# A change to a kernel

A Trainium2 kernel in Tile. Each change is traced through the code before it is run; then its result is given, and at the end why.

## The inputs

From the reference program:

~~~python
kernel_name = 'mk_macaron_d1_jaxref_r4_5a853a'
_drawn_inputs = setup_inputs
def setup_inputs(seed: int=0):
    np.random.seed(seed)
    _w = jnp.asarray
    def _L0_attn_setup():
        import jax, jax.numpy as jnp
        import numpy as np
        B, S, D, H = (2, 512, 256, 16)
        HD = D // H
        key = jax.random.key(seed)
        ks = jax.random.split(key, 5)
        return {'x': jax.random.normal(ks[0], (B, S, D), dtype=jnp.float32), 'qkv_w': jax.random.normal(ks[1], (3 * D, D), dtype=jnp.float32) * (1.0 / np.sqrt(D)), 'qkv_b': jax.random.normal(ks[2], (3 * D,), dtype=jnp.float32) * 0.02, 'proj_w': jax.random.normal(ks[3], (D, D), dtype=jnp.float32) * (1.0 / np.sqrt(D)), 'proj_b': jax.random.normal(ks[4], (D,), dtype=jnp.float32) * 0.02}
    _L0_attn_in = _L0_attn_setup()
    def _L0_ffn_setup():
        import jax, jax.numpy as jnp
        import numpy as np
        TOP_K = 4
        CAP_FACTOR = 4
        def swiglu(x, w1, w2, w3):
            return jax.nn.silu(x @ w1) * (x @ w3) @ w2
        key = jax.random.key(seed)
        ks = jax.random.split(key, 8)
        B, S, D, H, E = (2, 512, 256, 128, 32)
        Hs = 2 * H
        sd = lambda *sh: 1.0 / np.sqrt(sh[-2])
        x = jax.random.normal(ks[0], (B, S, D), dtype=jnp.float32)
        Wg = jax.random.normal(ks[1], (D, E), dtype=jnp.float32) * (1.0 / np.sqrt(D))
        W1 = jax.random.normal(ks[2], (E, D, H), dtype=jnp.float32) * (1.0 / np.sqrt(D))
        W3 = jax.random.normal(ks[3], (E, D, H), dtype=jnp.float32) * (1.0 / np.sqrt(D))
        W2 = jax.random.normal(ks[4], (E, H, D), dtype=jnp.float32) * (1.0 / np.sqrt(H))
        Ws1 = jax.random.normal(ks[5], (D, Hs), dtype=jnp.float32) * (1.0 / np.sqrt(D))
        Ws3 = jax.random.normal(ks[6], (D, Hs), dtype=jnp.float32) * (1.0 / np.sqrt(D))
        Ws2 = jax.random.normal(ks[7], (Hs, D), dtype=jnp.float32) * (1.0 / np.sqrt(Hs))
        return {'x': x, 'Wg': Wg, 'W1': W1, 'W2': W2, 'W3': W3, 'Ws1': Ws1, 'Ws2': Ws2, 'Ws3': Ws3}
    _L0_ffn_in = _L0_ffn_setup()
    _d = {'L0_attn_x': _L0_attn_in['x'], 'L0_attn_qkv_w': _L0_attn_in['qkv_w'], 'L0_attn_qkv_b': _L0_attn_in['qkv_b'], 'L0_attn_proj_w': _L0_attn_in['proj_w'], 'L0_attn_proj_b': _L0_attn_in['proj_b'], 'L0_ffn_Wg': _L0_ffn_in['Wg'], 'L0_ffn_W1': _L0_ffn_in['W1'], 'L0_ffn_W2': _L0_ffn_in['W2'], 'L0_ffn_W3': _L0_ffn_in['W3'], 'L0_ffn_Ws1': _L0_ffn_in['Ws1'], 'L0_ffn_Ws2': _L0_ffn_in['Ws2'], 'L0_ffn_Ws3': _L0_ffn_in['Ws3']}
    _x0 = _d['L0_attn_x']
    _d['L0_attn_x'] = jax.random.normal(jax.random.fold_in(jax.random.key(seed), 1), (1, 4096, 256), dtype=_x0.dtype)
    del _x0
    return _d
def setup_inputs(seed=0):
    import zlib
    import numpy as np
    out = dict(_drawn_inputs(seed))
    spreads = {}
    factors = {'L0_attn_proj_b': 3.162}
    for name, (base, spread) in spreads.items():
        noise = np.random.default_rng([zlib.crc32(name.encode()), seed]).standard_normal(out[name].shape)
        drawn = base * np.exp(spread * noise) if base else spread * noise
        out[name] = jnp.asarray(drawn.astype(out[name].dtype))
    for name, factor in factors.items():
        out[name] = (out[name] * factor).astype(out[name].dtype)
    return out
~~~

## The kernel

This version passes the check below. Parts that the changes do not touch are left out, as marked.

~~~python
from contextlib import ExitStack
import concourse.bass as bass
import concourse.tile as tile
from concourse import mybir
from concourse._compat import with_exitstack
from concourse.bass_isa import ReduceOp
from concourse.masks import make_identity, make_upper_triangular
F32 = mybir.dt.float32
I32 = mybir.dt.int32
U32 = mybir.dt.uint32
AF = mybir.ActivationFunctionType
ALU = mybir.AluOpType
AX = mybir.AxisListType
PSUM = bass.MemoryType.PSUM
DRAM = bass.MemoryType.DRAM
P = 128
T = 4096
D = 256
NT = T // P
NC = D // P
EPS = 1e-5
NH = 16
HD = 16
HP = 32
NG = NH * HP // P
HG = NH // NG
HV = HD + 1
QB = 512
QT = QB // P
NQB = T // QB
SCALE = 0.25
SAFE = 60.0
E = 32
K = 4
H = 128
HS = 256
CAP = 4 * T * K // E
S0 = 512
LOW = 256
BO = 128
NOV = 24
NOVMAX = 112
NSLOT = E * S0 + NOVMAX * BO
CLEARED = E * S0 + NOV * BO
LATER = (3, 4, 5, 6)
PIECES = 24
RW = D + 2 * K
KR = K + 1
BIG = float(1 << 20)
ORDERED = {getattr(mybir.EngineType, n) for n in ("PE", "Activation", "DVE", "SP")}
@with_exitstack
def kernel_body(
    ctx: ExitStack,
    tc: tile.TileContext,
    x: bass.AP,
    wqkv: bass.AP,
    bqk: bass.AP,
    bv: bass.AP,
    wproj: bass.AP,
    bproj: bass.AP,
    wg: bass.AP,
    wexp: bass.AP,
    ws13: bass.AP,
    ws2: bass.AP,
    out: bass.AP,
):
    nc = tc.nc
    const = ctx.enter_context(tc.tile_pool(name="const", bufs=1))
    dram = ctx.enter_context(tc.tile_pool(name="dram", bufs=1, space=DRAM))
    x_in = x.rearrange("b (t p) d -> p (b t) d", p=P)
    x_out = out.rearrange("b (t p) d -> p (b t) d", p=P)
    xgs = [dram.tile([NSLOT + P, RW], F32, name=f"xg{i}") for i in range(2)]
    ys = dram.tile([NSLOT + T * KR, D], F32, name="ys")
    by_token = ys[NSLOT:, :].rearrange("(t p k) d -> p t k d", p=P, k=KR)
    x1 = dram.tile([T, D], F32, name="x1")
    x1_at = x1[:].rearrange("(t p) d -> p t d", p=P)
    xTd = dram.tile([len(LATER), P, NC * QB], F32, name="xTd")
    qd = dram.tile([NQB, NG // 2, 2 * HG, HV, QB], F32, name="qd")
    ident = const.tile([P, P], F32, name="ident")
    make_identity(nc, ident[:])
    before = const.tile([P, P], F32, name="before")
    make_upper_triangular(nc, before[:], val=1.0, diag=False)
    ones = const.tile([P, P], F32, name="ones")
    nc.gpsimd.memset(ones[:], 1.0)
    def iota(name, shape, pattern, base, step):
        t = const.tile(shape, F32, name=name)
        nc.gpsimd.iota(
            t[:], pattern, base=base, channel_multiplier=step, allow_small_or_imprecise_dtypes=True
        )
        return t
# ... lines 91 to 95 left out
    first = const.tile([P, E], F32, name="first")
    nc.vector.tensor_scalar(first[:], iota_e[:], float(S0), None, ALU.mult)
    zeros = const.tile([P, RW], F32, name="zeros")
    nc.vector.memset(zeros[:], 0.0)
    wg_sb = const.tile([P, NC, E], F32, name="wg_sb")
    nc.scalar.dma_start(wg_sb[:], wg.rearrange("(c p) e -> p c e", p=P))
    ws13_sb = const.tile([P, NC, 2 * HS], F32, name="ws13_sb")
    nc.scalar.dma_start(ws13_sb[:], ws13.rearrange("(c p) h -> p c h", p=P))
    ws2_sb = const.tile([P, HS // P, D], F32, name="ws2_sb")
    nc.scalar.dma_start(ws2_sb[:], ws2.rearrange("(c p) d -> p c d", p=P))
    wproj_sb = const.tile([P, NG // 2, D], F32, name="wproj_sb")
# ... lines 107 to 113 left out
    bqk_sb = const.tile([P, 2 * NG], F32, name="bqk_sb")
    nc.scalar.dma_start(bqk_sb[:], bqk)
    def normalize(pool, xt, xn, n, on_act=False):
        mv = pool.tile([P, n, 2], F32, tag="mv", name="mv")
        for i in range(n):
            st = pool.tile([P, 6], F32, tag="st", name="st")
            nc.vector.bn_stats(st[:], xt[:, i, :])
            nc.vector.bn_aggr(mv[:, i, :], st[:])
        ve = pool.tile([P, n], F32, tag="ve", name="ve")
        nc.vector.tensor_scalar(ve[:], mv[:, :, 1], EPS, None, ALU.add)
        r = pool.tile([P, n], F32, tag="r", name="r")
        r2 = pool.tile([P, n], F32, tag="r2", name="r2")
        nc.vector.tensor_scalar(
            r2[:].bitcast(I32), ve[:].bitcast(I32), 1, None, ALU.arith_shift_right
        )
        nc.vector.tensor_scalar(
            r[:].bitcast(I32), r2[:].bitcast(I32), -1.0, float(0x5F3759DF), ALU.mult, ALU.add
        )
        for _ in range(3):
            nc.vector.scalar_tensor_tensor(r2[:], r[:], -0.5, r[:], ALU.mult, ALU.mult)
            nc.vector.tensor_mul(r2[:], r2[:], ve[:])
            nc.vector.scalar_tensor_tensor(r[:], r2[:], 1.5, r[:], ALU.add, ALU.mult)
        yield
        if on_act:
            nc.vector.scalar_tensor_tensor(r2[:], mv[:, :, 0], -1.0, r[:], ALU.mult, ALU.mult)
        for i in range(n):
            if on_act:
                nc.scalar.activation(
                    xn[i], xt[:, i, :], AF.Identity, bias=r2[:, i : i + 1], scale=r[:, i : i + 1]
                )
            else:
                nc.vector.tensor_scalar(
                    xn[i], xt[:, i, :], mv[:, i, 0:1], r[:, i : i + 1], ALU.subtract, ALU.mult
                )
    def turned(pm, xn, n, xT, copy):
        for c in range(NC):
            for i0 in range(0, n, QT):
                tp = pm.tile([P, QB], F32, tag="m", name="tp")
                for i in range(QT):
                    nc.tensor.transpose(
                        tp[:, i * P : (i + 1) * P], xn[i0 + i][:, c * P : (c + 1) * P], ident[:]
                    )
                copy(xT[:, c, i0 * P : (i0 + QT) * P], tp[:])
                yield
    class Layer:
        def __init__(self, index, keep, n, copy):
            self.index, self.n, self.copy = index, n, copy
            self.xg = xgs[index]
            self.nch = NT // n
            self.wk = keep.tile([P, NT, K], F32, name=f"wk{index}")
            self.sidx = keep.tile([P, NT, K], I32, name=f"sidx{index}")
            for name, m in (("count", E), ("held", E), ("total", 1), ("shift", E)):
                t = keep.tile([P, m], F32, name=f"{name}{index}")
                nc.vector.memset(t[:], 0.0)
                setattr(self, name, t)
            self.given = keep.tile([P, 3, self.nch, E], F32, name=f"given{index}")
        def route(self, ch, xt, pool, pm):
            n, t0 = self.n, ch * self.n
            count, held, total, shift = self.count, self.held, self.total, self.shift
            chunk = slice(t0, t0 + n)
            shape = [P, n, E]
            def tile(shape, name, dtype=F32, bufs=1):
                return pool.tile(shape, dtype, tag=name, name=name, bufs=bufs)
            def over_e(a):
                return a.unsqueeze(2).to_broadcast(shape)
            def over_t(a):
                return a.unsqueeze(1).to_broadcast(shape)
            xr = tile([P, n, RW], "xr", bufs=3 if self.index == 0 else 2)
            xT = tile([P, NC, n * P], "xT", bufs=self.nch if self.index == 0 else 1)
            self.xT = xT
            rows = [xr[:, i, 0:D] for i in range(n)]
            yield from normalize(pool, xt, rows, n, on_act=self.index == 0)
            yield
            yield from turned(pm, rows, n, xT, self.copy)
            lg = pm.tile([P, n, E], F32, tag="m", name="lg")
            for t in range(n):
# ... lines 190 to 201 left out
            nc.scalar.activation(sc[:], sc[:], AF.Exp)
            yield
            den = tile([P, n], "den_e")
            nc.vector.tensor_reduce(den[:], sc[:], AX.X, ALU.add)
            nc.vector.reciprocal(den[:], den[:])
            nc.vector.tensor_tensor(sc[:], sc[:], over_e(den[:]), ALU.mult)
            top = tile([P, n, 8], "top")
            idx = tile([P, n, 8], "idx", U32)
            for t in range(n):
                nc.vector.max(top[:, t, :], sc[:, t, :])
                nc.vector.max_index(idx[:, t, :], top[:, t, :], sc[:, t, :])
            nc.vector.tensor_scalar(
                xr[:, :, D + K :], iota_y[:, :n, :], float(t0 * P * KR), None, ALU.add
            )
            idxf = xr[:, :, D : D + K]
            nc.vector.tensor_copy(idxf, idx[:, :, 0:K])
            yield
            hot = [tile(shape, f"hot{k}") for k in range(K)]
            mask = tile(shape, "mask")
# ... lines 221 to 226 left out
            nc.vector.tensor_add(mask[:], mask[:], hot[3][:])
            yield
            pos_ps = pm.tile([P, 2, n, E], F32, tag="m", name="pos_ps")
            for i, lhs in ((0, ones), (1, before)):
# ... lines 231 to 243 left out
            nc.vector.tensor_add(pos[:], cum[:, 0:n, :], pos_ps[:, 1])
            yield
            need = tile([P, E], "need")
            nc.vector.tensor_scalar(need[:], count[:], float(BO - 1 - S0), 0.0, ALU.add, ALU.max)
            needi = tile([P, E], "needi", I32)
            nc.vector.tensor_copy(needi[:], need[:])
            nc.vector.tensor_scalar(
# ... lines 251 to 270 left out
            over = tile(shape, "over")
            nc.vector.tensor_scalar(over[:], pos[:], float(CAP), BIG, ALU.is_ge, ALU.mult)
            nc.vector.tensor_tensor(over[:], over[:], over_t(first[:]), ALU.add)
            step = tile(shape, "step")
            nc.vector.scalar_tensor_tensor(
                step[:], pos[:], float(S0), over_t(behind[:]), ALU.is_ge, ALU.mult
            )
            nc.vector.tensor_add(over[:], over[:], step[:])
            nc.vector.tensor_tensor(step[:], pos[:], over_t(full[:]), ALU.is_ge)
            nc.vector.tensor_tensor(step[:], step[:], over_t(anew[:]), ALU.mult)
            nc.vector.tensor_add(over[:], over[:], step[:])
            nc.vector.tensor_add(pos[:], pos[:], over[:])
            nc.vector.tensor_scalar(full[:], number, 0.0, None, ALU.is_gt)
            nc.vector.tensor_mul(full[:], full[:], anew[:])
            nc.vector.tensor_add(shift[:], shift[:], full[:])
            nc.vector.tensor_copy(held[:], need[:])
            yield
            slot = tile([P, n, K], "slot")
            for k in range(K):
                nc.vector.tensor_mul(hot[k][:], hot[k][:], pos[:])
                nc.vector.tensor_reduce(slot[:, :, k], hot[k][:], AX.X, ALU.add)
            beyond = tile([P, n, K], "beyond")
            nc.vector.tensor_scalar(beyond[:], slot[:], BIG, -BIG, ALU.is_ge, ALU.mult)
            nc.vector.tensor_add(self.sidx[:, chunk, :], slot[:], beyond[:])
            nc.vector.tensor_scalar(beyond[:], slot[:], BIG, 0.5, ALU.is_lt, ALU.mult)
            nc.vector.tensor_mul(self.wk[:, chunk, :], top[:, :, 0:K], beyond[:])
            group = f"scatter{self.index}"
            for t in range(n):
                for k in range(K):
                    ins = nc.gpsimd.indirect_dma_start(
                        out=self.xg[:],
                        out_offset=bass.IndirectOffsetOnAxis(
                            ap=self.sidx[:, t0 + t, k : k + 1], axis=0
                        ),
                        in_=xr[:, t, :],
                        in_offset=None,
                    ).ins
                    tc.declare_no_dep(ins, group=group, reason="rows of their own")
                    tc.add_to_no_dep_group(group, ins)
            yield
        def shared(self, ch, xt, xT, pool, pm):
            nh = HS // P
            for i0 in range(0, self.n, QT):
                hT = pool.tile([P, nh, QB], F32, tag="shT", name="shT")
                for hc in range(nh):
                    u = pool.tile([P, QB], F32, tag="u", name="u")
                    for j in range(2):
                        ps = pm.tile([P, QB], F32, tag="m", name="sh_ps")
                        h0 = j * HS + hc * P
                        for c in range(NC):
                            nc.tensor.matmul(
                                ps[:],
                                ws13_sb[:, c, h0 : h0 + P],
                                xT[:, c, i0 * P : (i0 + QT) * P],
                                start=(c == 0),
                                stop=(c == NC - 1),
                            )
                        if j == 0:
                            th = pool.tile([P, QB], F32, tag="th", name="th")
                            nc.scalar.activation(th[:], ps[:], AF.Tanh, scale=0.5)
                            nc.vector.scalar_tensor_tensor(
                                u[:], th[:], 1.0, ps[:], ALU.add, ALU.mult
                            )
                        else:
                            nc.vector.tensor_mul(hT[:, hc, :], u[:], ps[:])
                        yield
                for i in range(0, QT, 2):
                    o = pm.tile([P, 2, D], F32, tag="m", name="so")
                    for j in range(2):
                        for hc in range(nh):
                            nc.tensor.matmul(
                                o[:, j, :],
                                hT[:, hc, (i + j) * P : (i + j + 1) * P],
                                ws2_sb[:, hc, :],
                                start=(hc == 0),
                                stop=(hc == nh - 1),
                            )
                    t = i0 + i
                    nc.vector.scalar_tensor_tensor(
                        xt[:, t : t + 2, :], o[:], 0.25, xt[:, t : t + 2, :], ALU.mult, ALU.add
                    )
                    yield
            t0 = ch * self.n
            nc.sync.dma_start(by_token[:, t0 : t0 + self.n, K, :], xt[:])
        def shared_half(self, xt, xT, t0, pool, pm, bufs=3):
            nh = HS // P
            made = []
            for hc in range(nh):
                pair = []
                for j in range(2):
                    ps = pm.tile([P, QB], F32, tag="m", name="sh_ps")
# ... lines 362 to 371 left out
                th = pool.tile([P, QB], F32, tag="th", name="th", bufs=2 * bufs - 2)
                nc.scalar.activation(th[:], pair[0][:], AF.Tanh, scale=0.5)
                made.append((th, *pair))
            yield
            hT = pool.tile([P, nh, QB], F32, tag="shT", name="shT", bufs=bufs)
            for hc, (th, h1, h3) in enumerate(made):
                u = pool.tile([P, QB], F32, tag="u", name="u")
                nc.vector.scalar_tensor_tensor(u[:], th[:], 1.0, h1[:], ALU.add, ALU.mult)
                nc.vector.tensor_mul(hT[:, hc, :], u[:], h3[:])
            yield
            for i in range(0, QT, 2):
                o = pm.tile([P, 2, D], F32, tag="m", name="so")
# ... lines 384 to 393 left out
                nc.vector.scalar_tensor_tensor(part, o[:], 0.25, part, ALU.mult, ALU.add)
            nc.sync.dma_start(by_token[:, t0 : t0 + QT, K, :], xt)
            yield
        def low(self, pool):
            least = pool.tile([P, 1], F32, name="least", bufs=1)
            nc.vector.tensor_reduce(least[:], self.count[:], AX.X, ALU.min)
            flag = pool.tile([P, 1], I32, name="low", bufs=1)
            nc.vector.tensor_scalar(flag[:], least[:], float(LOW), None, ALU.is_lt)
            return flag
        def clear_low(self, pool):
            n = LOW // P
            shape = [P, E, n]
            at = pool.tile(shape, F32, name="at", bufs=1)
            nc.gpsimd.iota(
                at[:],
                [[0, E], [P, n]],
                base=0,
# ... lines 411 to 413 left out
            row = pool.tile(shape, F32, name="low_row", bufs=1)
# ... lines 415 to 421 left out
            count = self.count[:].unsqueeze(2).to_broadcast(shape)
            nc.vector.tensor_tensor(at[:], at[:], count, ALU.is_lt)
            nc.vector.tensor_scalar(at[:], at[:], float(NSLOT), None, ALU.mult)
            nc.vector.tensor_add(row[:], row[:], at[:])
            away = pool.tile([P, 1], F32, name="low_away", bufs=1)
            nc.vector.tensor_scalar(away[:], iota_p[:], float(NSLOT), None, ALU.add)
            rowi = pool.tile([P, E * n], I32, name="low_rowi", bufs=1)
# ... lines 429 to 431 left out
            for i in range(E * n):
                nc.gpsimd.indirect_dma_start(
                    out=self.xg[:],
                    out_offset=bass.IndirectOffsetOnAxis(ap=rowi[:, i : i + 1], axis=0),
                    in_=zeros[:],
                    in_offset=None,
                )
        def experts(self, low=None):
            if low is not None:
                few = nc.values_load(low[0:1, 0:1], min_val=0, max_val=1)
                with tc.If(few > 0), tc.tile_pool(name="low", bufs=1) as pool:
                    self.clear_low(pool)
            with (
                tc.tile_pool(name=f"expert{self.index}", bufs=3, reuse_waits="tile") as pool,
                tc.tile_pool(name=f"ps_t{self.index}", bufs=2, space=PSUM) as ps_t,
                tc.tile_pool(name=f"ps_h{self.index}", bufs=4, space=PSUM) as ps_h,
                tc.tile_pool(name=f"ps_o{self.index}", bufs=2, space=PSUM) as ps_o,
# ... lines 449 to 462 left out
        def share_out(self, pool, pm, scratch):
            def tile(n, name, dtype=F32, pool=pool):
                name = f"{name}_{self.index}"
                return pool.tile([P, n], dtype, tag=name, name=name, bufs=1)
            self.wrow = tile(NOVMAX, "wrow", I32)
            self.eb = tile(NOVMAX, "eb")
            self.more = tile(1, "more", I32)
            nc.vector.tensor_scalar(self.more[:], self.total[:], float(NOV), None, ALU.is_gt)
            whole = tile(1, "whole", I32, scratch)
            nc.vector.tensor_copy(whole[:], iota_p[:])
            nc.vector.tensor_scalar(
# ... lines 474 to 482 left out
            for h in range(self.nch // nch):
                columns = tile(3, f"columns{h}")
                for i in range(3):
                    tp = pm.tile([P, P], F32, tag="m", name="given_ps")
# ... lines 487 to 493 left out
                nc.vector.tensor_scalar(member[:], iota_b[:], columns[:, 0:1], None, ALU.is_ge)
                nc.vector.tensor_scalar(inside[:], iota_b[:], end[:], None, ALU.is_lt)
                nc.vector.tensor_mul(member[:], member[:], inside[:])
                halves.append((member, columns))
            ps = pm.tile([P, NOVMAX], F32, tag="m", name="eb_ps")
# ... lines 499 to 511 left out
        def clear_rest(self, pool, ps_t, halves):
            nch = P // E
            taken = pool.tile([P, nch, E], F32, tag="taken", name="taken", bufs=1)
# ... lines 515 to 521 left out
            tp = ps_t.tile([P, P], F32, tag="tp", name="taken_ps")
            nc.tensor.transpose(tp[:], taken[:].rearrange("p c e -> p (c e)"), ident[:])
            ps = ps_t.tile([P, NOVMAX], F32, tag="tp", name="limit_ps")
            for h, (member, columns) in enumerate(halves):
                limit = pool.tile([P, 1], F32, tag="limit", name="limit", bufs=1)
# ... lines 527 to 534 left out
            full = pool.tile([P, NOVMAX], F32, tag="full", name="full", bufs=1)
            nc.vector.tensor_scalar(full[:], iota_b[:], float(BO), iota_p[:], ALU.mult, ALU.add)
            row = pool.tile([P, NOVMAX], F32, tag="row", name="row", bufs=1)
            nc.vector.tensor_scalar(row[:], full[:], float(E * S0), None, ALU.add)
            nc.vector.tensor_tensor(full[:], full[:], ps[:], ALU.is_lt)
            nc.vector.tensor_scalar(full[:], full[:], float(NSLOT), None, ALU.mult)
            nc.vector.tensor_add(row[:], row[:], full[:])
            away = pool.tile([P, 1], F32, tag="away", name="away", bufs=1)
            nc.vector.tensor_scalar(away[:], iota_p[:], float(NSLOT), None, ALU.add)
            rowi = pool.tile([P, NOVMAX], I32, tag="rowi", name="rowi", bufs=1)
            nc.vector.tensor_scalar(rowi[:], row[:], away[:], None, ALU.min)
            for b in range(NOV, NOVMAX):
                nc.gpsimd.indirect_dma_start(
                    out=self.xg[:],
                    out_offset=bass.IndirectOffsetOnAxis(ap=rowi[:, b : b + 1], axis=0),
                    in_=zeros[:],
                    in_offset=None,
# ... lines 552 to 554 left out
            def weights(i):
                if i < len(blocks):
                    made.append(self.load_weights(*blocks[i], pool))
            def rows(i):
                if i < len(blocks):
                    made[i].update(self.load_rows(*blocks[i], pool))
# ... lines 561 to 574 left out
        def load_weights(self, kind, i, pool):
            tag = "w" if kind == "expert" else "wb"
            w = pool.tile([P, 2 * NC * H + D], F32, tag=tag, name=tag, bufs=4)
            if kind == "expert":
                nc.sync.dma_start(w[:], wexp[i * P : (i + 1) * P, :])
            else:
                nc.gpsimd.indirect_dma_start(
                    out=w[:],
                    out_offset=None,
                    in_=wexp,
                    in_offset=bass.IndirectOffsetOnAxis(ap=self.wrow[:, i : i + 1], axis=0),
                )
            return {"w": w}
        def load_rows(self, kind, i, pool):
            if kind == "expert":
                n, r, e = S0 // P, i * S0, float(i)
            else:
                n, r, e = 1, E * S0 + i * BO, self.eb[:, i : i + 1]
            tag = "xb" if n > 1 else "xbb"
            xb = pool.tile([P, n, RW], F32, tag=tag, name=tag)
            parts = n if kind == "expert" and i == 0 else 1
            rows = self.xg[r : r + n * P, :].rearrange("(p i) d -> p i d", p=P)
            for a in range(0, n, n // parts):
# ... lines 598 to 600 left out
        def turn(self, b, pool, ps_t):
            n, xb = b["n"], b["xb"]
            xT = pool.tile([P, NC, S0], F32, tag="xT", name="xT", bufs=2)
            for c in range(NC):
                tp = ps_t.tile([P, S0], F32, tag="tp", name="xbt_ps")
# ... lines 606 to 609 left out
                if c % 2:
                    nc.vector.tensor_copy(xT[:, c, : n * P], tp[:, : n * P])
                else:
                    nc.scalar.copy(xT[:, c, : n * P], tp[:, : n * P])
            pair = pool.tile([P, S0 // P, K], F32, tag="pair", name="pair")
# ... lines 615 to 617 left out
            to = pool.tile([P, S0 // P], F32, tag="to", name="to")
            nc.vector.tensor_reduce(to[:, :n], pair[:, :n], AX.X, ALU.add)
            toi = pool.tile([P, S0 // P], I32, tag="toi", name="toi", bufs=12)
            slot = iota_s[:] if n > 1 else iota_p[:]
            nc.vector.scalar_tensor_tensor(
                toi[:, :n], slot, float(b["r"]), to[:, :n], ALU.add, ALU.max
            )
            b["xT"], b["toi"] = xT, toi
        def first_half(self, b, pool, ps_h):
            w, xT, n = b["w"], b["xT"], b["n"]
            h = []
            for j in range(2):
                ps = ps_h.tile([P, S0], F32, tag="h", name="h")
# ... lines 631 to 639 left out
            s1 = pool.tile([P, S0], F32, tag="s1", name="s1", bufs=2)
            nc.scalar.activation(s1[:, : n * P], h[0][:, : n * P], AF.Silu)
            hT = pool.tile([P, S0], F32, tag="hT", name="hT", bufs=2)
            nc.vector.tensor_mul(hT[:, : n * P], s1[:, : n * P], h[1][:, : n * P])
            b["hT"] = hT
        def second_half(self, b, pool, ps_o):
            w2, hT, n = b["w"][:, 2 * NC * H :], b["hT"], b["n"]
            yb = pool.tile([P, S0 // P, D], F32, tag="yb", name="yb", bufs=6)
            group = f"send{self.index}"
            for i0 in range(0, n, 2):
                m = min(2, n - i0)
                o = ps_o.tile([P, 2, D], F32, tag="o", name="o")
# ... lines 652 to 655 left out
                if i0 % 4:
                    nc.scalar.copy(yb[:, i0 : i0 + m, :], o[:, :m, :])
                else:
                    nc.vector.tensor_copy(yb[:, i0 : i0 + m, :], o[:, :m, :])
            for i in range(n):
                ins = nc.gpsimd.indirect_dma_start(
                    out=ys[:],
                    out_offset=bass.IndirectOffsetOnAxis(ap=b["toi"][:, i : i + 1], axis=0),
                    in_=yb[:, i, :],
                    in_offset=None,
# ... lines 666 to 668 left out
        def finished(self, pool, t, xt):
            y = pool.tile([P, KR, D], F32, tag="y", name="y")
            nc.sync.dma_start(y[:], by_token[:, t, :, :])
            self.add_up(y, t, xt)
        def add_up(self, y, t, xt):
            for k in range(K):
                nc.vector.scalar_tensor_tensor(
                    xt,
                    y[:, k, :],
                    self.wk[:, t, k : k + 1],
                    y[:, K, :] if k == 0 else xt,
                    ALU.mult,
                    ALU.add,
                )
    def first_front(layer, keep):
        n = layer.n
        with (
            tc.tile_pool(name="front", bufs=2) as pool,
            tc.tile_pool(name="ps_f", bufs=8, space=PSUM) as pm,
            tc.manual_schedule(engines=ORDERED),
        ):
            rows = 8
            zero = pool.tile([P, rows * RW], F32, name="zero", bufs=1)
            nc.vector.memset(zero[:], 0.0)
            nch = layer.nch
            xts = [
                pool.tile([P, n, D], F32, tag="x", name="xt", bufs=nch) for _ in range(nch)
            ]
            def load(ch, m):
                for i in range(0, n, m):
                    t = ch * n + i
                    nc.sync.dma_start(xts[ch][:, i : i + m, :], x_in[:, t : t + m, :])
# ... lines 701 to 716 left out
            )
            routes = [layer.route(ch, xts[ch], pool, pm) for ch in range(nch)]
            xTs = []
            def go_on(ch, pieces):
                for _ in range(pieces):
                    next(routes[ch])
            turns = NC * n // QT
            def norm(ch):
                go_on(ch, 2)
                xTs.append(layer.xT)
            def halves():
                for h in range(NT // QT):
                    ch, i = divmod(h, n // QT)
                    yield layer.shared_half(
                        xts[ch][:, i * QT : (i + 1) * QT, :],
                        xTs[ch][:, :, i * QB : (i + 1) * QB],
                        h * QT,
                        pool,
                        pm,
                    )
            half = halves()
            late = []
            def finish():
                while late:
                    next(late.pop(0))
            norm(0)
            go_on(0, turns)
            norm(1)
            for ch in range(nch):
# ... lines 746 to 749 left out
                go_on(ch, 2)
                one, two = (next(half), next(half)) if ch > 0 else (iter(()), iter(()))
                next(one, None)
                go_on(ch, 3)
                next(one, None)
                next(two, None)
                if ch + 2 < nch:
                    norm(ch + 2)
                next(one, None)
                next(two, None)
                if ch > 0:
                    late.append(two)
            flag = layer.low(keep)
            layer.share_out(keep, pm, pool)
            for it in half:
                next(it)
                next(it)
                finish()
                late.append(it)
            finish()
        return flag
    def projections(layer, side):
        keep, kT, v = side
        norm = keep.tile([P, 2, NQB], F32, name="norm")
        sums = keep.tile([P, NC, NQB], F32, name="sums")
        with (
            tc.tile_pool(name="proj", bufs=2, reuse_waits="tile") as pool,
            tc.tile_pool(name="ps_p", bufs=8, space=PSUM) as pm,
            tc.manual_schedule(engines=ORDERED),
        ):
            wqk_sb = pool.tile([P, NC, 2, NG // 2, P], F32, name="wqk_sb", bufs=1)
# ... lines 781 to 791 left out
            bias_sb = pool.tile([P, 2, NG // 2], F32, name="bias_sb", bufs=1)
            swapped = pool.tile([P, 2 * NG], F32, name="swapped", bufs=1)
# ... lines 794 to 799 left out
            high_half = pool.tile([P, 1], F32, name="high_half", bufs=1)
# ... lines 801 to 805 left out
            one_row = pool.tile([P, 1], F32, name="one_row", bufs=1)
            nc.vector.tensor_scalar(one_row[:], behind[:], SCALE, None, ALU.mult)
            wv_sb = pool.tile([P, NC, NH, HD], F32, name="wv_sb", bufs=1)
# ... lines 809 to 815 left out
            bv_sb = pool.tile([1, NH, HD], F32, name="bv_sb", bufs=1)
            nc.scalar.dma_start(bv_sb[:], bv.rearrange("o (h r) -> o h r", r=HP)[:, :, :HD])
            bproj_sb = pool.tile([P, D], F32, name="bproj_sb", bufs=1)
            nc.scalar.dma_start(bproj_sb[:], bproj.to_broadcast([P, D]))
            nc.vector.memset(v[:, :, :, HD : HD + 1], 1.0)
            def fetch(t):
                y = pool.tile([P, KR, D], F32, tag="y", name="y", bufs=6)
                nc.sync.dma_start(y[:], by_token[:, t, :, :])
                return y
            ys_of = {}
            def begin(c):
                xt = pool.tile([P, QT, D], F32, tag="x", name="xt")
# ... lines 828 to 831 left out
                xn = pool.tile([P, QT, D], F32, tag="xn", name="xn")
                rows = [xn[:, i, :] for i in range(QT)]
                for _ in normalize(pool, xt, rows, QT):
                    pass
                nc.gpsimd.tensor_tensor(
                    xt[:], xt[:], bproj_sb[:].unsqueeze(1).to_broadcast([P, QT, D]), ALU.add
# ... lines 838 to 840 left out
            def queries_or_keys(c, i, xT):
# ... lines 842 to 850 left out
                part = pool.tile([P, NG // 2, QB], F32, tag="q", name="q", bufs=3)
                for h in range(NG // 2):
                    ps = pm.tile([P, QB], F32, tag="m", name="qk_ps")
# ... lines 854 to 865 left out
                    sq = pool.tile([P, QB], F32, tag="sq", name="sq", bufs=NG)
# ... lines 867 to 876 left out
            def norms(c, i, squares):
                ps = pm.tile([P, QB], F32, tag="m", name="sq_ps")
                for h in range(NG // 2):
                    nc.tensor.matmul(
                        ps[h * 2 * HP : (h + 1) * 2 * HP, :],
                        of_half,
                        squares[h][:],
                        start=True,
                        stop=True,
                    )
                nc.vector.tensor_reduce(norm[:, i, c : c + 1], ps[:], AX.X, ALU.max)
            def values(c, xT):
                for t in range(0, QT, 2):
                    ps = pm.tile([P, 2, D], F32, tag="m", name="v_ps")
                    for a in range(2):
# ... lines 892 to 898 left out
                        for cc in range(NC):
# ... lines 900 to 905 left out
                            )
                    t0 = c * QT + t
                    nc.scalar.copy(
                        v[:, t0 : t0 + 2, :, 0:HD],
                        ps[:].rearrange("p a (h r) -> p a h r", r=HD),
                    )
# ... lines 912 to 914 left out
            for c in range(NQB):
                xT = pool.tile([P, NC, QB], F32, tag="xT", name="xT")
                sums_of = iter([sums[:, cc, c : c + 1] for cc in range(NC)])
                for _ in turned(
# ... lines 919 to 922 left out
                    lambda out, ps: nc.scalar.activation(
                        out, ps, AF.Identity, accum_out=next(sums_of)
                    ),
                ):
                    pass
                q2 = queries_or_keys(c, 0, xT)
                if c + 1 < NQB:
# ... lines 930 to 935 left out
            most = small.tile([P, 3], F32, name="most")
            nc.vector.tensor_reduce(most[:, 0:2], norm[:], AX.X, ALU.max)
            mean_in = small.tile([P, NC], F32, name="mean_in")
            nc.vector.tensor_reduce(mean_in[:], sums[:], AX.X, ALU.add)
            nc.vector.tensor_scalar(mean_in[:], mean_in[:], 1.0 / T, None, ALU.mult)
            ps = pm.tile([P, NG // 2], F32, tag="m", name="kmean_ps")
# ... lines 942 to 950 left out
            mean = small.tile([P, NG // 2], F32, name="mean")
            nc.vector.tensor_add(mean[:], ps[:], bias_sb[:, 1, :])
            nc.vector.tensor_mul(mean[:], mean[:], mean[:])
            ps = pm.tile([P, 1], F32, tag="m", name="mean_ps")
# ... lines 955 to 963 left out
            bound = small.tile([P, 2], F32, name="bound")
# ... lines 965 to 968 left out
            top = small.tile([P, 2], F32, name="top")
            nc.gpsimd.partition_all_reduce(top[:], bound[:], P, ReduceOp.max)
            shift = small.tile([P, 1], F32, name="shift")
            nc.vector.tensor_scalar(shift[:], top[:, 0:1], -1.0, SAFE, ALU.mult, ALU.add)
            nc.vector.tensor_scalar(shift[:], shift[:], 0.0, -4 * SAFE, ALU.min, ALU.max)
            low = small.tile([P, 1], F32, name="low")
            nc.vector.tensor_sub(low[:], shift[:], top[:, 1:2])
            within = small.tile([P, 1], F32, name="within")
            nc.vector.tensor_scalar(within[:], low[:], -SAFE, None, ALU.is_ge)
            flag = small.tile([P, 1], I32, name="flag")
# ... lines 979 to 982 left out
    def read_queries(q, b, g):
        for j in range(HG):
            nc.sync.dma_start(q[j * HP : j * HP + HV, :], qd[b, g // 2, 2 * j + g % 2])
    def take_maxima(kT):
        with (
            tc.tile_pool(name="maxima", bufs=2, reuse_waits="tile") as pool,
            tc.tile_pool(name="ps_x", bufs=3, space=PSUM) as ps_x,
        ):
            for b in range(NQB):
                for g in range(NG):
                    q = pool.tile([P, QB], F32, tag="q", name="q")
                    nc.vector.memset(q[:], 0.0)
                    read_queries(q, b, g)
                    most = pool.tile([P, QB], F32, tag="most", name="most")
                    for t in range(QT):
                        neg = pool.tile([P, P], F32, tag="neg", name="neg")
                        nc.gpsimd.memset(neg[:], 0.0)
                        for j in range(HG):
                            rows = slice(j * HP, (j + 1) * HP)
                            part = pool.tile([P, NQB // 2], F32, tag="part", name="part")
                            for i in range(NQB // 2):
                                ps = ps_x.tile([P, 2, QB], F32, tag="s", name="max_ps")
# ... lines 1005 to 1020 left out
                        tp = ps_x.tile([P, P], F32, tag="m", name="neg_ps", bufs=1)
# ... lines 1022 to 1029 left out
    class Banks:
        RING = 6
        def __init__(self, pool):
            self.all = pool.tile([P, self.RING + 2, QB], F32, name="banks")
            self.next = 0
            self.turn = 0
            self.over = False
            self.lent = 0
        def acc(self):
            return self.all[:, self.RING + self.turn, :]
        def other(self):
            return self.RING + 1 - self.turn
        def tile(self, shape, dtype, tag, name):
            self.lent = 1
            if self.over:
                self.next = (self.next + 1) % (self.RING + 2)
            bank = self.all[:, self.next if self.over else self.other(), :]
            n = 1
            for m in shape[1:]:
                n *= m
            names = "abcd"[: len(shape) - 1]
            sizes = dict(zip(names, shape[1:]))
            return bank[:, :n].rearrange(f"p ({' '.join(names)}) -> p {' '.join(names)}", **sizes)
        def scores(self):
            n = HG
            banks, runs = [], []
            if not self.lent:
                banks.append(self.other())
                runs.append([0])
                n -= 1
            self.lent = max(0, self.lent - 1)
            ring = [(self.next + i) % self.RING for i in range(n)]
            self.next = (self.next + n) % self.RING
            for i, k in enumerate(ring):
                banks.append(k)
                if i >= 2 and len(runs[-1]) == 1 and k == ring[i - 1] + 1:
                    runs[-1].append(len(banks) - 1)
                else:
                    runs.append([len(banks) - 1])
            return banks, runs
    def attention(layer, kT, v, shift, keep):
# ... lines 1071 to 1073 left out
        with (
            tc.tile_pool(name="attend", bufs=2, reuse_waits="tile") as pool,
            tc.tile_pool(name="ps_a", bufs=1, space=PSUM) as ps_a,
            tc.manual_schedule(engines=ORDERED),
        ):
            pm = Banks(ps_a)
            nc.vector.memset(pm.all[:, Banks.RING :, :], 0.0)
            q_tiles = [pool.tile([P, QB], F32, name=f"q{i}", bufs=1) for i in range(3)]
            for q in q_tiles:
                nc.vector.memset(q[:], 0.0)
            def load_queries(b, g):
                q = q_tiles[(b * NG + g) % 3]
                read_queries(q, b, g)
                qs[b, g] = q
            def shift_queries(b, g):
                q = qs[b, g]
                nc.vector.tensor_scalar(q[:], q[:], shift[:], None, ALU.add)
            def load_x(b):
                xs[b] = pool.tile([P, QT, D], F32, tag="x", name="xq")
                nc.sync.dma_start(xs[b][:], x1_at[:, b * QT : (b + 1) * QT, :])
            def scores(b, g, t):
                banks, runs = pm.scores()
                q = qs[b, g]
                for j in range(HG):
                    rows = slice(j * HP, (j + 1) * HP)
                    nc.tensor.matmul(
                        pm.all[:, banks[j], :],
                        kT[rows, g, t * P : (t + 1) * P],
                        q[rows, :],
                        start=True,
                        stop=True,
                    )
                ex = pool.tile([P, HG, QB], F32, tag="ex", name="ex", bufs=3)
                for run in runs:
                    i, k, n = run[0], banks[run[0]], len(run)
                    nc.scalar.activation(
                        ex[:, i : i + n, :], pm.all[:, k : k + n, :], AF.Exp, scale=SCALE
                    )
                return ex
# ... lines 1113 to 1128 left out
            def divide(n, b, g, acc):
                o = pool.tile([P, QB], F32, tag="o", name="o")
                nc.vector.tensor_copy(o[:], acc)
                den = pool.tile([P, QB], F32, tag="den", name="den", bufs=1)
                nc.vector.stream_shuffle(den[:], o[:], [HD] * HP)
                nc.vector.reciprocal(den[:], den[:])
                if g % 2 == 0:
                    both = pool.tile([P, QB], F32, tag="both", name="both", bufs=3)
# ... lines 1137 to 1139 left out
                    )
                else:
                    both = outs[b, g // 2]
                    nc.vector.scalar_tensor_tensor(
# ... lines 1144 to 1146 left out
                    nc.vector.tensor_add(both[:], both[:], den[:])
                if g == NG - 1 and b < NQB - 1:
                    for i in range(0, QT, 2):
                        at(n + 5 + i, lambda i=i: project_out(b, i))
                    free = [
                        m
                        for m in range(n + 9, n + 1 + NG * NT)
                        if 3 <= (m - n - 1) % NT <= 24 and (m - n - 1) % 3 == 0
                    ]
                    for m, f in zip(free, front(b)):
                        at(m, f)
            def at(n, f):
                later.setdefault(n, []).append(f)
            def front(b):
                made = {}
                def piece():
                    if "it" not in made:
                        made["it"] = both()
                    next(made["it"], None)
                def both():
                    xt = xs[b]
                    yield from layer.route(b, xt, pool, pm)
                    if b not in LATER:
                        yield from layer.shared(b, xt, layer.xT, pool, pm)
                    elif b < NQB - 2:
                        nc.sync.dma_start(x1_at[:, b * QT : (b + 1) * QT, :], xt[:])
                        nc.sync.dma_start(
                            xTd[b - LATER[0]], layer.xT[:].rearrange("p c q -> p (c q)")
                        )
                return [piece] * PIECES
            def project_out(b, i):
                pr = pm.tile([P, 2, D], F32, tag="m", name="pr_ps")
# ... lines 1179 to 1185 left out
                            stop=(h == NG // 2 - 1),
                        )
                part = xs[b][:, i : i + 2, :]
                nc.vector.tensor_add(part, part, pr[:])
            load_queries(0, 0)
            shift_queries(0, 0)
            load_x(0)
            for i in range(CLEARED // P):
                at(
                    i + 1,
                    lambda i=i: nc.sync.dma_start(
                        xgs[1][i * P : (i + 1) * P, :], zeros[:]
                    ),
                )
            at(0, lambda: nc.vector.memset(zeros[:], 0.0))
            for n, (b, g, t) in enumerate(steps):
                if t == 0 and n + NT < len(steps):
                    nb, ng, _ = steps[n + NT]
                    at(n + 2, lambda nb=nb, ng=ng: load_queries(nb, ng))
                    at(n + 11, lambda nb=nb, ng=ng: shift_queries(nb, ng))
                    if ng == 0:
                        at(n + 2, lambda nb=nb: load_x(nb))
            ahead = 2
            parts = {n: scores(*steps[n]) for n in range(ahead)}
            for n, step in enumerate(steps):
                if n + ahead < len(steps):
                    parts[n + ahead] = scores(*steps[n + ahead])
                values(n, *step, parts.pop(n))
            for n in sorted(later):
                for f in later[n]:
                    f()
            pm.over = True
            last = NQB - 1
            layer.copy = nc.scalar.copy
            halves = {}
            def half(b, xt, xT):
                halves[b] = layer.shared_half(xt, xT, b * QT, pool, pm, bufs=2)
            half(last - 1, xs[last - 1][:], layer.xT)
            for b in LATER[:-1]:
                both = pool.tile([P, HG, QB], F32, tag="ex", name="ex", bufs=3)
                n = NC * QB
# ... lines 1227 to 1229 left out
                nc.sync.dma_start(x_of, x1_at[:, b * QT : (b + 1) * QT, :])
                half(b, x_of, flat[:, :n].rearrange("p (c q) -> p c q", c=NC))
            def go_on(b, pieces=1):
                for _ in range(pieces):
                    next(halves[b])
            go_on(last - 1, 2)
            for i in range(0, QT, 2):
                project_out(last, i)
            route = layer.route(last, xs[last], pool, pm)
            next(route)
            next(route)
            go_on(last - 1)
            go_on(LATER[0])
            for _ in range(NC + 1):
                next(route)
            go_on(LATER[0])
            go_on(LATER[1])
            for _ in range(3):
                next(route)
            go_on(LATER[0])
            for _ in range(2):
                next(route)
            half(last, xs[last][:], layer.xT)
            rest = [*LATER[1:-1], last]
            go_on(rest[0])
            layer.share_out(keep, pm, pool)
            for b, after in zip(rest, rest[1:]):
                go_on(after, 2)
                go_on(b)
            go_on(rest[-1])
    of_head = const.tile([P, HG, HP // HG], F32, name="of_head")
    nc.gpsimd.memset(of_head[:], 1.0)
    for base, step, sign in ((0, -HP, 1), (HD - 1, HP, -1)):
        nc.gpsimd.affine_select(
            of_head[:],
            of_head[:],
            pattern=[[step, HG], [0, HP // HG]],
            compare_op=ALU.is_ge,
            fill=0.0,
            base=base,
            channel_multiplier=sign,
        )
    of_both = const.tile([P, 2, HG, HP // HG], F32, name="of_both")
# ... lines 1273 to 1284 left out
    rows = const.tile([P, HG], F32, name="rows")
# ... lines 1286 to 1295 left out
    behind = const.tile([P, 1], F32, name="behind")
    nc.vector.tensor_reduce(behind[:], rows[:], AX.X, ALU.add)
    low_half = const.tile([P, 1], F32, name="low_half")
    nc.vector.tensor_reduce(low_half[:], of_head[:, :, 0], AX.X, ALU.add)
    with tc.tile_pool(name="keep0", bufs=1) as keep:
# ... lines 1301 to 1303 left out
        side = ctx.enter_context(tc.tile_pool(name="side", bufs=1, side="right"))
        with tc.tile_pool(name="kv", bufs=1, side="right", reuse_waits="tile") as kv:
            kT = kv.tile([P, NG, T], F32, name="kT")
            v = kv.tile([P, NT, NH, HV], F32, name="v")
# ... lines 1308 to 1314 left out
    with (
        tc.tile_pool(name="last", bufs=6, reuse_waits="tile") as pool,
        tc.manual_schedule(engines=ORDERED),
    ):
        ready = []
        for t in range(NT):
            xt = pool.tile([P, D], F32, tag="x", name="xt")
# ... lines 1322 to 1327 left out
_OUTS = [((1, T, D), "float32")]
def _laid_out(np, i):
# ... lines 1330 to 1336 left out
    def by_partition(a):
        return a.reshape(E, NC, P, H).transpose(0, 2, 1, 3).reshape(E, P, NC * H)
    return {
# ... lines 1340 to 1346 left out
        "wexp": np.concatenate(
            [by_partition(i["L0_ffn_W1"]), by_partition(i["L0_ffn_W3"]), i["L0_ffn_W2"]], axis=2
        ).reshape(E * P, 2 * NC * H + D),
        "ws13": np.concatenate([i["L0_ffn_Ws1"], i["L0_ffn_Ws3"]], axis=1),
        "ws2": i["L0_ffn_Ws2"],
    }
def kernel(**inputs):
# ... lines 1354 to 1361 left out
    for name, a in laid_out.items():
        a = _np.ascontiguousarray(a)
        arrays[f"in_{name}_dram"] = a
        args.append(
            nc.dram_tensor(
                f"in_{name}_dram", a.shape, _mybir.dt.from_np(a.dtype), kind="ExternalInput"
            ).ap()
        )
    for i, (shape, dtype) in enumerate(_OUTS):
        dt = _mybir.dt.from_np(_np.dtype(dtype))
        args.append(nc.dram_tensor(f"out_{i}_dram", shape, dt, kind="ExternalOutput").ap())
# ... lines 1373 to 1378 left out
~~~

## The check

Each version is built for the chip and then run in the instruction-level simulator with its race detector on. The run must end, and the outputs must be finite and agree with the reference within bounds. A version can fail by a data race, a semaphore race, a deadlock, NaN or inf, wrong values, a read of memory that it has not written, or a refusal by the build. The simulator fills memory that was never written with NaN and refuses most reads of bytes that still belong to an earlier tile. Tile gives a tile its slot at its first write; tiles of one tag take their slots in the order in which the code first writes them, while other ready work may be reordered; a deadlock over slots is found when the kernel is built.

## Change 1, to the kernel above

~~~diff
--- before.py
+++ after.py
@@ -43,7 +43,7 @@
 NSLOT = E * S0 + NOVMAX * BO
 CLEARED = E * S0 + NOV * BO
 LATER = (3, 4, 5, 6)
-PIECES = 24
+PIECES = 28
 RW = D + 2 * K
 KR = K + 1
 BIG = float(1 << 20)
@@ -291,22 +291,33 @@
                 nc.vector.tensor_reduce(slot[:, :, k], hot[k][:], AX.X, ALU.add)
             beyond = tile([P, n, K], "beyond")
             nc.vector.tensor_scalar(beyond[:], slot[:], BIG, -BIG, ALU.is_ge, ALU.mult)
-            nc.vector.tensor_add(self.sidx[:, chunk, :], slot[:], beyond[:])
-            nc.vector.tensor_scalar(beyond[:], slot[:], BIG, 0.5, ALU.is_lt, ALU.mult)
-            nc.vector.tensor_mul(self.wk[:, chunk, :], top[:, :, 0:K], beyond[:])
+            kept = tile([P, n, K], "kept")
+            nc.vector.tensor_scalar(kept[:], slot[:], BIG, 0.5, ALU.is_lt, ALU.mult)
+            nc.vector.tensor_mul(self.wk[:, chunk, :], top[:, :, 0:K], kept[:])
+            if self.index == 0:
+                nc.vector.tensor_add(self.sidx[:, chunk, :], slot[:], beyond[:])
+            else:
+                nc.vector.tensor_add(slot[:], slot[:], beyond[:])
             group = f"scatter{self.index}"
             for t in range(n):
+                rows = self.sidx[:, t0 + t, :]
+                if self.index > 0:
+                    at = pool.tile([P, K], I32, tag="at", name="at", bufs=2 * QT)
+                    nc.vector.tensor_copy(at[:], slot[:, t, :])
+                    rows = at[:]
                 for k in range(K):
                     ins = nc.gpsimd.indirect_dma_start(
                         out=self.xg[:],
                         out_offset=bass.IndirectOffsetOnAxis(
-                            ap=self.sidx[:, t0 + t, k : k + 1], axis=0
+                            ap=rows[:, k : k + 1], axis=0
                         ),
                         in_=xr[:, t, :],
                         in_offset=None,
                     ).ins
                     tc.declare_no_dep(ins, group=group, reason="rows of their own")
                     tc.add_to_no_dep_group(group, ins)
+                if self.index > 0:
+                    yield
             yield
         def shared(self, ch, xt, xT, pool, pm):
             nh = HS // P
@@ -1247,8 +1258,8 @@
             for _ in range(3):
                 next(route)
             go_on(LATER[0])
-            for _ in range(2):
-                next(route)
+            for _ in route:
+                pass
             half(last, xs[last][:], layer.xT)
             rest = [*LATER[1:-1], last]
             go_on(rest[0])
~~~

### Trace

1. Hunks in order.
- `PIECES` goes from 24 to 28: the length of the list that `front(b)` returns.
- In `route`, a new tile `kept` ([P, n, K] F32) replaces the second use of `beyond`. Layer 0 still writes `sidx`; layer 1 adds into `slot` in place.
- Layer 1 gets tiles `at` ([P, K] I32, 2*QT = 8 buffers), one for each t, as the offsets of the scatters. It also gets one `yield` per t.
- In the tail of `attention`, the last two `next(route)` become `for _ in route`.

2. Are the new operands legal and written first? `kept` is written by `tensor_scalar` just before `tensor_mul` reads it. `slot` is filled by the four `tensor_reduce` calls and then added to `beyond`. `tensor_copy(at[:], slot[:, t, :])` is a VectorE cast from F32 to I32 in SBUF, as `needi` already does. The DMA reads `rows[:, k : k + 1]`, one column. For layer 0, `rows = self.sidx[:, t0 + t, :]` gives the same element as before. The earlier list `rows` is rebound only after `turned` has finished with it. These close.

3. Do the `at` buffers suffice? One chunk takes four of the eight slots (with n = 4, since `front` passes `xs[b]` of [P, QT, D]). The scatters of a chunk are issued in the same piece as its copy, so a later chunk waits only on DMAs already issued. No cycle there. The growth is small: 8 tiles of 16 bytes, each padded to 32, plus `kept` at 64 bytes per partition in layer 1 and 128 in layer 0.

4. How many `next` calls does layer 1's route need? The printed yields are `normalize` 1, one after it, `turned` NC * 1 = 2, after Exp 1, after `idxf` 1, after `mask` 1, after `pos` 1, after `held` 1, and the final 1. That is 10. The old tail called 2 + (NC + 1) + 3 + 2 = 10 and then relied on the scatters being issued, so the left-out lines of `route` hold no further yield. The new route has 14 yields. The tail's `for _ in route` drains all of them after 8 calls, so the last chunk is complete.

5. How many pieces does `both()` need for b = 0, 1, 2, which are outside `LATER`? `shared` with n = 4 has one i0 trip: 2 hc * 2 j = 4 yields, then i = 0, 2 gives 2 yields. After these stands `nc.sync.dma_start(by_token[:, t0 : t0 + self.n, K, :], xt[:])`, reached only by one more `next`.
- Old: 10 + 6 + 1 = 17.
- New: 14 + 6 + 1 = 21.

By number, the new pieces are: 9 ends at the `held` yield, 10 to 13 scatter t = 0 to 3, 14 reaches the final yield, 15 to 18 are the two hidden halves, 19 and 20 are the output sums into `xt`, and 21 is the DMA that reads `xt`.

6. Are there enough places? NG = 16*32/128 = 4 and NT = 32. Let o = m - n - 1, from 8 to 127, with o % 32 in 3..24 and o % 3 == 0.
- o = 9, 12, ..., 24: 6 places.
- o = 36, 39, ..., 54: 7 places, total 13.
- o = 69, 72, ..., 87: 7 places, total 20.
- o = 99, 102, ..., 120: 8 places, total 28.

So 28 pieces fit the 28 places, and 21 are used. By count nothing is dropped. But piece 21 falls at o = 99, where the old last piece, 17, fell at o = 78.

7. Does anything stand between o = 87 and o = 99 that needs `xt` to be finished? The tile `xs[b] = pool.tile([P, QT, D], F32, tag="x", name="xq")` comes from `attend` with `bufs=2`. Its loads are placed by `if ng == 0: at(n + 2, lambda nb=nb: load_x(nb))` when `steps[n + NT]` begins a new block. Inside a block that is the step where g = 3 and t = 0, o = 96, so the load runs at o = 98. The call of `divide` is in the left-out part of `values`; the printed `n + 1 + NG * NT` and `(m - n - 1) % NT` fit n as the last step of a block, the reading taken here.

8. First trip, during block 1. `front(0)` works on xs[0], and xs[1] holds the other slot of tag `x`. At o = 98 `load_x(2)` makes the third tile and writes it with `nc.sync.dma_start(xs[b][:], x1_at[...])`. Its slot must be that of xs[0]. A slot is released only after all accessors of its tile. One accessor of xs[0] is the `by_token` store of piece 21, at o = 99, also on `nc.sync`.

9. Could the scheduler put the store first? `tc.manual_schedule(engines=ORDERED)` surrounds this code and `ORDERED` contains "SP", so the SP queue keeps code order: the load of xs[2] first, the store of xs[0] second. The load waits for the slot, the slot waits for the store, and the store stands behind the load. That is a cycle. Before the change the store was at o = 78, ahead of the load.

10. Do other blocks behave alike? For b = 1 and 2 the same holds with `load_x(3)` and `load_x(4)`. For b = 3 to 5 the two stores come in piece 15, o = 72, before 98. For b = 6 the route ends by piece 15 and no load of a later x follows. So the fault first appears at b = 0.

11. PSUM places: every `pm.tile` in a moved piece is still written and consumed inside that piece, and o % 32 stays in 3..24. The 20 earlier places are the same as before, and with every borrow used up inside its piece at o % 32 in 3..24, none reaches across a turn. The changed rotation gives no separate finding.

12. Weighing: operands, tiles and the drained tail close. The four extra yields push the last read of `xt` from piece 17 to piece 21, one step past the load that needs its slot. With SP in code order the cycle is there on every schedule, and slot deadlocks are found at build. The forecast is a deadlock reported while the kernel is built. The remaining doubt is the left-out call site of `divide`.

Verdict before the run: it deadlocks (chance of passing: 6 in 100).

### Result

The version deadlocked.

~~~text
DeadlockException: Deadlock detected!
Tile xq_22679 (needed by I-22680, InstDMACopy from kernel.py::1104) is waiting for a slot of tag 'x' of pool 'attend' (bufs=2); all of that tag's slots are held by xq_19426, xq_20788.
If the tiles on a line above must be live at the same time, raise bufs= for their tag or give some of them another tag.
  line 1384, in kernel: with _tile.TileContext(nc) as tc:
~~~

## Trying a fix

Step 9 found it: the refused `xq_22679` is `load_x(2)`, and `xq_19426` and `xq_20788` are likely xs[0] and xs[1] in `bufs=2`. The store must precede o = 98; the route's empty fourteenth piece can go, keeping one piece per scatter row.

~~~diff
--- before.py
+++ after.py
@@ -317,5 +317,5 @@
                     tc.declare_no_dep(ins, group=group, reason="rows of their own")
                     tc.add_to_no_dep_group(group, ins)
-                if self.index > 0:
+                if self.index > 0 and t < n - 1:
                     yield
             yield
~~~

The final `yield` now ends the piece of t = 3, so `route` has 13 yields and `both()` takes 13 + 6 + 1 = 20 pieces. The `by_token` store falls at o = 87, eleven steps ahead of the load at o = 98. No tile or buffer is added. The tail drains the route whatever its count. What remains open is a second fault behind the deadlock, such as the unwritten `sidx1` or the shifted bank rotation. Chance of passing: 87 in 100.

The patched version passed the check.

The run confirms that with the store at piece 20 the build finds no slot cycle, and that neither `sidx1` nor the bank rotation fails the check; the patched version was not run on a chip. The patch cures the fault for the check: only the empty piece goes, and every scatter row keeps its own. The places o = 87 and o = 98 still rest on step 7's reading of the left-out call of `divide`.

## Why change 1 failed

A queue kept in code order cannot pass a load whose slot is freed only by a later entry of that queue. The order comes from `tc.manual_schedule(engines=ORDERED)`, which lists "SP", and the slot limit from `bufs=2` of tag `x`. Nothing in `if ng == 0:` ensures that the store comes first: before the change only its place at o = 78 protected these lines.

On a chip. The build stops while the instructions are being ordered, so no program exists and nothing reaches a chip.

The trace in hindsight. The forecast was right, and by the real cause. Steps 5, 6 and 7 decided it and hold, and step 9 closed the cycle.

Step 7 rested on a left-out line, the call of `divide` in `values`, and read its n as the last step of a block. The deadlock on tag `x` of `attend` fits that reading, and so does the pass once the store stands a place earlier. Step 4 inferred from the old tail's 10 calls that the left-out lines of `route` hold no further yield, and the results fit this too. Steps 3 and 11 saw no fault in the `at` slots or the banks. The patched version keeps the `at` tiles, and its hidden halves and output sums each come one place earlier than in change 1; for that rotation of the banks the pass bears step 11 out.

To carry over. When yields are added to a generator whose pieces are spread over loop steps, recompute the step of its last access to each rotated tile and compare it with the step of the first write that reuses the slot, above all when both sit on one queue kept in code order.
